# A change to a kernel

A Trainium2 kernel in raw Bass. Each change is traced through the code before it is run; then its result is given, and at the end why.

## The inputs

The reference program's inputs, by name, type and shape:

~~~text
x: float32 [16, 128, 256]
ctx_512: float32 [16, 128, 64]
L0_attn_conv_w: float32 [8192, 1, 4]
L0_attn_w_qkv: float32 [256, 8192]
L0_attn_w_z: float32 [256, 4096]
L0_attn_w_b: float32 [256, 32]
L0_attn_w_a: float32 [256, 32]
L0_attn_w_out: float32 [4096, 256]
L0_attn_dt_bias: float32 [32]
L0_attn_A_log: float32 [32]
L0_attn_norm_w: float32 [128]
L0_ffn_Wr: float32 [256, 7]
L0_ffn_br: float32 [7]
L0_ffn_gate_bias: float32 [7]
L0_ffn_Wup: float32 [7, 256, 256]
L0_ffn_bup: float32 [7, 256]
L0_ffn_Wgate: float32 [7, 256, 256]
L0_ffn_bgate: float32 [7, 256]
L0_ffn_Wdown: float32 [7, 256, 256]
L0_ffn_bdown: float32 [7, 256]
L0_ffn_Wsu: float32 [256, 256]
L0_ffn_bsu: float32 [256]
L0_ffn_Wsg: float32 [256, 256]
L0_ffn_bsg: float32 [256]
L0_ffn_Wsd: float32 [256, 256]
L0_ffn_bsd: float32 [256]
~~~

## The kernel

This version passes the check below. Parts that the changes do not touch are left out, as marked.

~~~python
import concourse.bass as bass
from concourse import mybir
from contextlib import ExitStack
B, S, H = 16, 128, 256
HV, HK = 32, 16
NSTEP = 4 * HK
LAG3, LAG4 = 9, 10
EARLY = 8
SLOTS = 10
RING = 12
# ... lines 11 to 17 stand in the diff
Q_ST, Q_AG, Q_RS = 96, 192, 224
Q_MX, Q_RC, Q_XO = 256, 288, 320
# ... lines 20 to 25 left out
cst xt_ps x_raw x_hi x_lo ba_ps ab pos e_ab u_ab ln_u inv_u a_exp sp gcum gcum_sb hj gt_ps gt_sb
hi_kq lo_kq hi_v lo_v hi_z lo_z wo_scaled
# ... lines 28 to 41 stand in the diff
RAMP_DVE = "s0 S6 s1 S7 W4 E0 s2 w0 Z W6 X0 s4 s3 s5 w2 E1 X1"
LAST_PE = "s0 s1 s2 S6 S7 W3 W4 n V0 w0 W7 W6 T0 s3 W5 s4 s5 w1 w2 V1 s6 T1 s7 w3 w4 v0 w6 w7 r0 t0 w5 r1 v1"
LAST_ACT = "s0 W3 S6 S7 s1 W7 s2 W5 s4 s3 w1 s5 n w3 s6 s7 w7 r0 w5"
# ... lines 45 to 50 left out
def mixed_steps(first, ramp, last, order):
    for b in range(B + 5):
        e0 = 2 * (b - 5)
        for step in (order if b >= RAMP else last if b == RAMP - 1 else ramp if b else first).split():
            kind, i = step[0], int(step[-1]) if step[-1].isdigit() else 0
            back = 2 if kind == "Z" else kind in "SWVETXA"
            if kind in "swvetxSWVETXAZ":
                if 0 <= b - back < B and not (b == 1 and step in ("S6", "S7")):
# ... lines 59 to 64 stand in the diff
                yield kind, b + 1, 0
            elif step in ("r0", "r1", "p0", "p1", "p2") and 4 <= b <= B and b % 4 == 0:
                yield step, b // 4 - 1, 0
            elif step in ("r2", "r3", "r4") and 5 <= b <= B + 1 and b % 4 == 1:
                yield step, b // 4 - 1, 0
            elif kind in "ugd" and b >= 5:
                yield kind, e0 + (step[1] == "b"), i
            elif kind in "fh" and b >= 5 and e0 % 8 == 6:
                yield kind, e0 // 8, i
            elif kind == "H" and b >= 6 and e0 % 8 == 0:
                yield "h", e0 // 8 - 1, i
    yield "h", 3, 1
# ... lines 77 to 83 stand in the diff
N_SCORE, N_WTR = nth(PE_STEPS, "s", range(8)), nth(PE_STEPS, "w", range(8))
# ... lines 85 to 92 left out
def decoder_layer(nc, x, ctx_kv, conv_w, w_qkv, w_z, w_b, w_a, w_out, dt_bias, a_log, norm_w,
# ... lines 94 to 101 left out
    with st:
        width = {}
        def sb(name, *dims):
            n = 1
            for d in dims:
                n *= d
            t = st.enter_context(nc.sbuf_tensor(name, [128, n], f32))
            width[name] = n
            return t
        def at(t, off, dims, p0=0, pn=128):
            w = width[t.name]
            return bass.AP(t, p0 * w + off, [[w, pn]] + [list(d) for d in dims])
# ... lines 114 to 116 left out
        def ps(i, off=0, dims=((1, 512),), p0=0, pn=128):
            return at(PS[i], off, dims, p0, pn)
        sem = {k: st.enter_context(nc.semaphore("s_" + k)) for k in SEMS}
# ... lines 120 to 129 left out
        Y = sb("Y", B, H)
# ... lines 131 to 134 left out
        WO = sb("WO", 2, 256)
        EB = sb("EB", 3, 2, 4, 128)
        A1 = sb("A1", 2, 4, 128)
        A2 = sb("A2", 2, 4, 128)
        Q2 = sb("Q2", 2, 4, 128)
        SZ = sb("SZ", 2, 4, 2, 128)
        DL = sb("DL", 8, 128)
# ... lines 142 to 146 left out
        CW = sb("CW", 64, 4)
        IDN = sb("IDN", 128)
        TRI = sb("TRI", 128)
# ... lines 150 to 155 stand in the diff
            width[name] = n
            return t
        with ExitStack() as first:
            BP = sbr("BP", SLOTS * 2048, f32, stack=first)
            XH, XL = sbr("XH", 4096, stack=first), sbr("XL", 4096, stack=first)
            WH, WL = sbr("WH", 1536, stack=first), sbr("WL", 1536, stack=first)
# ... lines 162 to 170 left out
        full = [[1, 1024]]
        idn = at(IDN, 0, [[1, 128]])
        one = at(SM, C_ONE, [[1, 1]])
        pr8 = range(8)
        def q(off, dims, p0=0, pn=128):
            return at(A1, off, dims, p0, pn)
        def kq_buf(n):
            return A2 if n < 8 and n % 2 else A1
        def z_half(m, i):
# ... lines 180 to 187 stand in the diff
            return at(TTF, (u % 2) * 1024 + off, dims, p0, pn)
        def raw(e8, off=0, n=1024):
# ... lines 190 to 208 left out
        with nc.Block() as block:
            @block.sync
            def _(sp):
# ... lines 212 to 234 left out
                def load_z(hk):
                    if hk:
                        sp.wait_ge(sem["lo_z"], hk)
                    else:
                        sp.wait_ge(sem["ba_ps"], 2)
                    sp.dma_start(at(WR, W_Z, [[256, 2], [1, 256]]),
# ... lines 241 to 247 stand in the diff
                    j, g = divmod(n, 4)
                    sp.wait_ge(sem["bp"], 4 * n + 4)
                    if j >= 2:
                        sp.wait_ge(sem["ld_xb"], 16 * (j - 1))
                    for c in range(4):
                        sp.dma_start(x_scr[j % 2, c, 8 * g:8 * g + 8].rearrange("i s t -> s i t"),
                                     slot(n, 32 * c, [[256, 8], [1, 32]], 32 * c, 32)).then_inc(sem["st_x"], 16)
# ... lines 255 to 282 left out
                        sp.wait_ge(sem["d_mm"], 2 * (m - 2) + 2)
# ... lines 284 to 288 left out
                def load_rows(n):
                    hk, g = divmod(n, 4)
                    if n >= 3:
                        sp.wait_ge(sem["bp"], 4 * (n - 3) + 4)
# ... lines 293 to 301 left out
                        sp.wait_ge(sem["o_mm"], 2 * (NSTEP - 10) + 2)
# ... lines 303 to 357 left out
                        sp.wait_ge(sem["bp"], 4 * NSTEP)
# ... lines 359 to 370 left out
                sp.wait_ge(sem["o_mm"], 2 * NSTEP)
# ... lines 372 to 391 left out
            def _(pool):
# ... lines 393 to 397 left out
                def split_lo(name, off, j):
                    pool.wait_ge(sem["hi_" + name], j + 1)
                    pool.tensor_tensor(at(WL, off, [[1, 512]]), at(WR, off, [[1, 512]]), at(WH, off, [[1, 512]]).bitcast(f32),
                                       ALU.subtract).then_inc(sem["lo_" + name], 1)
                def x1_pow(g):
# ... lines 403 to 408 stand in the diff
                    if hk == 0:
                        pool.wait_ge(sem["ld_small"], 96)
                    pool.tensor_scalar(w, w, at(SM, C_NW, [[1, 1]]), 1.0, ALU.mult, ALU.mult).then_inc(sem["wo_scaled"], 1)
                def decay(n):
                    hk, g = divmod(n, 4)
# ... lines 414 to 429 left out
                        pool.wait_ge(sem["d_mm"], 2 * NSTEP)
# ... lines 431 to 455 left out
                for n in range(NT):
                    m, k = n - LAG3, n - LAG4
                    vn = m + 1
                    s1, s3, sv = n < NSTEP, 0 <= m < NSTEP, 0 <= vn < NSTEP
# ... lines 460 to 465 left out
                    if s3 and m % 4 == 3 and m + 1 < NSTEP:
                        split_lo("z", W_Z, m // 4 + 1)
                    if n < EARLY:
# ... lines 469 to 480 stand in the diff
                        decay(n + 2)
# ... lines 482 to 485 left out
                    if m == NSTEP - 1:
# ... lines 487 to 504 stand in the diff
                        if j >= 2:
                            pool.wait_ge(sem["vv"], 4 * (4 * j - 4))
                        pool.tensor_tensor(at(SM, C_SK + (j % 2) * 16, [[4, 4], [1, 4]]), at(SM, C_NK, [[4, 4], [1, 4]]),
                                           at(SM, C_PH, [[0, 4], [1, 4]]), ALU.pow).then_inc(sem["sk"], 1)
                    if NSTEP - 4 <= k < NSTEP - 2:
                        x1_pow(k % 4)
                    if m == NSTEP - 2:
                        mk = q(Q_MK, [[1, 16]])
                        pool.wait_ge(sem["bp"], 4 * NSTEP)
# ... lines 514 to 522 left out
                        for c, half in ((3, 8), (4, 4)):
                            pool.wait_ge(sem["cc"], c)
                            pool.tensor_tensor(q(Q_MK, [[1, half]]), q(Q_MK, [[1, half]]), q(Q_MK + half, [[1, half]]),
                                               ALU.add).then_inc(sem["cc"], 1)
                        for j in range(7):
                            pool.memset(q(Q_W8 + j, [[1, 1]]), 8.0 - j)
                        pool.memset(q(Q_P, [[1, 64]]), 1.0).then_inc(sem["cc"], 1)
# ... lines 530 to 535 stand in the diff
                        for kt in range(2):
                            pool.wait_ge(sem["x2_hi"], 2 * a + kt + 1)
                            if a >= 2:
                                pool.wait_ge(sem["up"], 16 * (a - 1))
                            elif a:
                                pool.wait_ge(sem["o_mm"], 2 * NSTEP)
                            pool.tensor_tensor(x2_lo(a, kt * 512, 512), at(Q2, kt * 512, [[1, 512]]),
                                               x2_hi(a, kt * 512, 512).bitcast(f32), ALU.subtract).then_inc(sem["x2_lo"], 1)
# ... lines 544 to 559 left out
            def _(act):
# ... lines 561 to 565 left out
                        act.wait_ge(sem["v_proj"], 8 * j)
                    if j and name == "z":
                        act.wait_ge(sem["z_mm"], 8 * j)
                    act.activation(at(WH, off, [[1, 512]]), at(WR, off, [[1, 512]]), ACT.Copy).then_inc(sem["hi_" + name], 1)
                def kq_tap3(n):
# ... lines 571 to 573 left out
                        act.wait_ge(sem["sq"], back + 1)
                    if n == 0:
                        act.wait_ge(sem["ld_small"], 96)
                    for i, tile in enumerate((HK + n // 4, n // 4)):
                        act.wait_ge(sem["kq_proj"], 2 * n + 1 + i)
                        act.activation(at(kq_buf(n), i * 512, [[1, 512]]), ps(i), ACT.Copy,
                                       scale=at(CW, tile * 4 + 3, [[1, 1]])).then_inc(sem["kq_tap3"], 1)
                def decay_exp(n):
                    act.wait_ge(sem["dec"], 2 * n + 2)
                    act.activation(at(EB, (n % 3) * 1024, full), at(EB, (n % 3) * 1024, full), ACT.Exp).then_inc(sem["dec_exp"], 1)
                def v_tap3(n, i):
                    if n:
                        act.wait_ge(sem["v_tr"], 2 * n)
                    elif i == 0:
                        act.wait_ge(sem["kq_mm"], 2 * 7 + 2)
                        act.wait_ge(sem["sq"], 7 + 1)
# ... lines 590 to 612 stand in the diff
                        act.wait_ge(sem["score"], max(N_SCORE[b - 2, i] for i in pr8))
                    if b == 0:
                        act.wait_ge(sem["inv"], INV_OPS * HK)
                    act.activation(at(X, (b % 2) * 256, [[1, 256]]), ps(t_bank(b), 0, [[1, 256]]), ACT.Copy,
                                   scale=8.0 ** -0.5).then_inc(sem["x1_T"], 1)
                    if b >= 2:
                        act.wait_ge(sem["kb"], 2 * (b - 1))
                    act.activation(at(X, 512 + (b % 2) * 256, [[1, 256]]), ps(t_bank(b), 256, [[1, 256]]), ACT.Copy).then_inc(sem["x1_T"], 1)
# ... lines 621 to 625 left out
                        act.wait_ge(sem["o_mm"], 2 * (NSTEP - 9 + e8) + 2)
                    for part in range(2):
                        act.activation(halves(e8, part * 1024, 512).bitcast(f32r), raw(e8, part * 512, 512), ACT.Copy).then_inc(sem["raw_hi"], 1)
                def u2_copy(n):
# ... lines 630 to 632 left out
                    act.activation(at(U2, 0, [[1, 512]], 64, 64), ps(7, 0, [[1, 512]], 64, 64), ACT.Copy,
                                   scale=-1.0).then_inc(sem["u2_sb"], 1)
# ... lines 635 to 650 left out
                for h in range(2):
                    act.wait_ge(sem["ln_u"], h + 1)
                    act.activation(at(DL, h * 512, [[1, 512]]), at(X, h * 512, [[1, 512]]), ACT.Exp, scale=-1.0).then_inc(sem["inv_u"], 1)
                for n in range(NT):
# ... lines 655 to 660 stand in the diff
                        act.wait_ge(sem["u1"], vn + 1)
# ... lines 662 to 669 stand in the diff
                    if sv:
                        act.wait_ge(sem["tt64"], vn + 1)
                        for i in range(2):
                            act.activation(tt(vn, 32 + 64 * i, [[128, 8], [1, 32]], 64 * i, 32),
                                           ps(6 + i, 0, [[32, 8], [1, 32]], 64 * i, 32), ACT.Copy).then_inc(sem["tt64_sb"], 1)
# ... lines 675 to 701 left out
                    if s3:
                        act.wait_ge(sem["tt128"], m + 1)
                        act.activation(tt(m, 64, [[128, 8], [1, 64]], 0, 64), ps(6, 0, [[64, 8], [1, 64]], 0, 64),
                                       ACT.Copy).then_inc(sem["tt128_sb"], 1)
# ... lines 706 to 711 left out
                    if n == 0:
# ... lines 713 to 725 stand in the diff
                            decay_exp(n + 2)
                    if sv:
                        act.wait_ge(sem["v_conv"], 6 * vn + 6)
# ... lines 729 to 735 stand in the diff
                    if EARLY <= n and n + 1 < NSTEP:
                        kq_tap3(n + 1)
                    if sv:
                        act.wait_ge(sem["sk"], vn // 4 + 1)
                        if m >= 0:
                            act.wait_ge(sem["d_mm"], 2 * m + 2)
                        for b in range(4):
                            act.wait_ge(sem["v_tr"], 2 * vn + 1 + b // 2)
# ... lines 744 to 750 stand in the diff
                    if m in (NSTEP - 3, NSTEP - 2):
                        act.wait_ge(sem["ld_ctx"], 16)
                        act.wait_ge(sem["o_mm"], 2 * (NSTEP - 5) + 2)
                        for g in range(2 * (m - NSTEP + 3), 2 * (m - NSTEP + 3) + 2):
                            act.activation(at(CX, 8 * g, [[32, 128], [1, 8]]), at(TI, 0, [[8, 128], [1, 8]]),
# ... lines 756 to 763 stand in the diff
                            act.wait_ge(sem["w_tr"], N_WTR[a - 1, i])
# ... lines 765 to 799 left out
                            act.wait_ge(sem["bias_T"], 1)
# ... lines 801 to 809 left out
            def _(dve):
# ... lines 811 to 824 left out
                def inverse(j):
# ... lines 826 to 840 left out
                    for s in (2, 4, 8):
# ... lines 842 to 859 left out
                        for it in range(min(nb, s)):
                            if nb <= s:
                                o, xo, to = it * s ** 3, it * blk + s * 33, it * s * s
                                dims = ([[s * s, s], [s, s], [1, s]], [[0, s], [32, s], [1, s]], [[s, s], [1, s], [0, s]])
                            else:
                                o, xo, to = it * s * s, s * 33, it * s
# ... lines 866 to 902 left out
                def pump(room):
                    nonlocal spare
                    spare = min(spare, 0.0) + room * rate
                    while spare > 0 and under_way:
                        cost = next(under_way[0], 0)
                        if cost == 0:
# ... lines 909 to 915 stand in the diff
                        t = dve.bn_stats(q(Q_ST + 6 * b, [[1, 6]]), y_row(b))
# ... lines 917 to 965 left out
                spl = sem["sp"]
# ... lines 967 to 996 left out
                def products(n, h):
                    dve.wait_ge(sem["dec_exp"], n + 1)
                    if n >= SLOTS:
                        dve.wait_ge(sem["o_mm"], 2 * (n - SLOTS) + 2)
                    dve.wait_ge(sem["kq_mm"], 2 * n + 1 + h)
                    for v in range(2):
                        dve.tensor_tensor(slot(n, h * 1024 + v * 256, [[512, 2], [128, 2], [1, 128]]),
# ... lines 1004 to 1019 stand in the diff
                        if n:
                            dve.wait_ge(sem["nq_tr"], n // 4)
                        dve.tensor_copy(at(NQR, 0, [[1, 128]]), ps(3, 0, [[1, 128]])).then_inc(sem["nq_row"], 1)
                    else:
                        dve.wait_ge(sem["nq_row"], n)
                        dve.tensor_tensor(at(NQR, 0, [[1, 128]]), at(NQR, 0, [[1, 128]]), ps(3, 0, [[1, 128]]),
                                          ALU.add).then_inc(sem["nq_row"], 1)
# ... lines 1027 to 1033 left out
                                      ALU.add, ALU.mult).then_inc(sem["nq"], 1)
# ... lines 1035 to 1040 left out
                for n in range(NT):
                    m, k = n - LAG3, n - LAG4
                    vn = m + 1
                    s1, s3, s4, sv = n < NSTEP, 0 <= m < NSTEP, 0 <= k < NSTEP, 0 <= vn < NSTEP
# ... lines 1045 to 1053 left out
                        norm_rows(n - 1)
# ... lines 1055 to 1060 stand in the diff
                    if n % 4 == 0 and 4 <= n <= NSTEP:
                        under_way.append(inverse(n // 4 - 1))
# ... lines 1063 to 1074 left out
                        decay_base(1)
                    pump(500)
# ... lines 1077 to 1085 stand in the diff
                    if s3:
                        gate(m, 1)
# ... lines 1088 to 1096 left out
                        dve.tensor_copy(q(0, [[1, 32]]), ps(3, 0, [[1, 32]])).then_inc(sem["bias_T"], 1)
# ... lines 1098 to 1102 left out
                def top(f, c):
# ... lines 1104 to 1108 left out
                    dve.tensor_tensor(r(Q_T), r(Q_T), q(Q_W8, [[0, 4], [1, 7]]), ALU.mult).then_inc(rt, 1)
# ... lines 1110 to 1114 left out
                    dve.scalar_tensor_tensor(r(Q_BG), r(f), NEG, r(Q_BG), ALU.mult, ALU.add).then_inc(rt, 1)
# ... lines 1116 to 1127 stand in the diff
                        apply_x1(i - 1)
# ... lines 1129 to 1224 left out
            def _(pe):
                def three(out, sa, sb_, ma, mb, kt):
                    pe.matmul(out, sa, ma, start=(kt == 0), stop=False)
                    pe.matmul(out, sa, mb, start=False, stop=False)
                    return pe.matmul(out, sb_, ma, start=False, stop=(kt == 1))
                def proj(bank, off, g):
                    for kt in range(2):
                        w, xo = off + kt * 256, kt * 2048 + g * 512
                        t = three(ps(bank), at(WH, w, [[1, 128]]), at(WL, w, [[1, 128]]), at(XH, xo, [[1, 512]]),
                                  at(XL, xo, [[1, 512]]), kt)
                    return t
# ... lines 1236 to 1245 left out
                            pe.wait_ge(sem["v_conv"], 6 * vn + 5 + i)
# ... lines 1247 to 1251 left out
                def norms(n):
                    pe.wait_ge(sem["sq"], n + 1)
                    pe.wait_ge(sem["bp"], 4 * n + 4)
                    if n % 4 == 0 and n:
                        pe.wait_ge(sem["nq"], n // 4)
                    for half in range(2):
                        for b in range(4):
                            t = pe.matmul(ps(3, 0, [[1, 128]], 32 * b, 32), at(PICK, 31 - n % 4 - 4 * (1 - half), [[1, 32]]),
                                          at(Q2, half * 512 + b * 128, [[1, 128]]), start=(half == 0), stop=(half == 1))
                    t.then_inc(sem["nq_mm"], 1)
# ... lines 1262 to 1270 stand in the diff
                    pe.wait_ge(*free[bank])
                    for kt in range(2):
# ... lines 1273 to 1296 left out
                def decay_sums(h):
                    pe.wait_ge(sem["sp"], 6 * h + 6)
                    pe.matmul(ps(6, h * 256, [[1, 256]]), at(TRI, 0, [[1, 128]]), at(TM, h * 512, [[1, 256]]),
                              start=True, stop=True).then_inc(sem["gcum"], 1)
                    pe.wait_ge(sem["gcum_sb"], h + 1)
# ... lines 1302 to 1318 stand in the diff
                    if n + LAG3 - 1 < NSTEP:
                        pe.wait_ge(sem["kq_conv"], 6 * (n + LAG3 - 1) + 5 + i)
# ... lines 1321 to 1353 stand in the diff
                def u2(n, pr):
                    return pe.matmul(ps(7, pr * 64, [[1, 64]], 64, 64), slot(n, pr * 256 + 64, [[1, 64]], 0, 64),
                                     at(TA, pr * 64, [[1, 64]], 0, 64), start=True, stop=True)
# ... lines 1357 to 1366 stand in the diff
                        t = pe.matmul(ps(4 + i, j * 128, [[1, 128]]), tt(m, pr * 128, [[1, 128]]), at(VV, pr * 128, [[1, 128]]),
                                      start=True, stop=True)
                    t.then_inc(sem["d_mm"], 1)
                def outputs(m, i):
                    pe.wait_ge(sem["delta"], 2 * m + 1 + i)
# ... lines 1372 to 1384 stand in the diff
                    m, k = n - LAG3, n - LAG4
                    vn = m + 1
                    s1, s3, s4, sv = n < NSTEP, 0 <= m < NSTEP, 0 <= k < NSTEP, 0 <= vn < NSTEP
                    if s3:
                        z_proj(m, 0)
                    if sv:
                        pe.wait_ge(sem["ld_ta"], 48 * (vn + 1))
                        if m >= 1:
                            pe.wait_ge(sem["og"], 2 * m)
                        for pr in pr8:
                            for i in range(2):
                                r0 = 64 * i
# ... lines 1397 to 1399 left out
                    if n < EARLY:
# ... lines 1401 to 1408 stand in the diff
                        for pr in pr8:
                            t = pe.matmul(ps(6, 256 + pr * 32, [[1, 32]], 32, 32), tt(vn, pr * 128 + 32, [[1, 32]], 32, 32),
                                          at(U1, pr * 32, [[1, 32]], 32, 32), start=True, stop=True)
                        t.then_inc(sem["t64"], 1)
                        for pr in pr8:
                            for i in range(2):
                                r0 = 32 + 64 * i
# ... lines 1416 to 1428 left out
                    if s3:
                        pe.wait_ge(sem["u2_sb"], m + 1)
                    for pr in pr8:
# ... lines 1432 to 1435 left out
                        if sv:
# ... lines 1437 to 1452 stand in the diff
                                    pe.wait_ge(sem["nq"], n // 4)
                            t = pe.matmul(ps(2 + b // 2, (b % 2) * 256, [[1, 256]]), at(buf, b * 128, [[1, 128]]),
                                          at(buf, b * 128, [[512, 2], [1, 128]]), start=True, stop=True)
# ... lines 1456 to 1464 stand in the diff
                        deltas(m, 1)
                    if n >= EARLY:
                        kq_proj(n + 1)
                    if sv:
                        pe.wait_ge(sem["v_silu"], vn + 1)
                        for b in range(4):
                            if b % 2 == 0 and s3:
                                pe.wait_ge(sem["delta"], 2 * m + 1 + b // 2)
# ... lines 1473 to 1475 left out
                                t.then_inc(sem["v_tr"], 1)
# ... lines 1477 to 1483 left out
                    if m == NSTEP - 2:
                        pe.wait_ge(sem["ld_c"], 144)
                        pe.wait_ge(sem["nq"], HK)
                        for c in range(4):
# ... lines 1488 to 1499 stand in the diff
                            pe.wait_ge(sem["kb"], 2 * a + 2)
# ... lines 1501 to 1614 left out
~~~

## The check

Each version is built for the chip and then run in the instruction-level simulator with its race detector on. The run must end, and the outputs must be finite and agree with the reference within bounds. A version can fail by a data race, a semaphore race, a deadlock, NaN or inf, wrong values, a read of memory that it has not written, or a refusal by the build. The simulator fills memory that was never written with NaN and refuses most reads of bytes that still belong to an earlier tile.

## Change 1, to the kernel above

~~~diff
--- before.py
+++ after.py
@@ -11,7 +11,7 @@
 NT = NSTEP + LAG4
 NEG = -1.0e30
 C_ONE, C_NW, C_M2, C_MQ, C_M1, C_PH, C_MH = 0, 1, 2, 3, 7, 9, 13
-C_NK, C_R2, C_SK, C_NQ, C_SS, C_RR, C_XS = 24, 212, 144, 48, 96, 112, 128
+C_NK, C_R2, C_SK, C_NQ, C_RR, C_XS = 24, 212, 144, 48, 112, 128
 C_DT, C_AL = 144, 176
 W_KQ, W_V, W_Z = 0, 512, 1024
 Q_BUP, Q_BGT, Q_WR, Q_BR, Q_GB, Q_W8, Q_MK = 0, 16, 32, 48, 56, 64, 72
@@ -28,14 +28,14 @@
 kq_proj kq_tap3 kq_conv kq_silu sq nq_mm nq_row nq_tr nq nk r2 rk sk kq_mm bp
 dec dec_exp inv
 zeros u1 u1_sb t64 t64_sb tt64 tt64_sb u2 u2_sb tt128 tt128_sb
-z_mm z_silu v_proj v_tap3 v_conv v_silu v_tr vv d_mm delta o_mm og ss xs rr on on_tr on_T out_mm y_add
+z_mm z_silu v_proj v_tap3 v_conv v_silu v_tr vv d_mm delta o_mm og og_sq og_mm og_row og_tr xs rr out_mm y_v0 y_v1 y_add
 ln_x1 ln_pow x1 cc bias_tr bias_T ctx_rep x1_tr x1_T kb
 score smax exp w_tr wt_act wt_dve pv ot_sb o_tr att ln0 pow0 x2 ln1 pow1 x3
 x2_tr x2_T x2_hi x2_lo gate_mm route route_exp p_tr p_T bias_mm y_bias
 up u u_hi u_lo gate g_silu glu down y_exp""".split()
 RAMP = 5
 FIRST_PE = "s0 s2 s1 n o2 o0 s3 s4 s5 w0 o1 s6 s7 w1 w2"
-FIRST_ACT = "s0 s1 s2 o0 n s3 s4 w1 s5 s6 s7"
+FIRST_ACT = "s0 s1 s2 o2 n s3 s4 s5 o1 w1 s6 s7"
 FIRST_DVE = "s0 s1 s2 o0 s3 s4 s5 w0 o1 s6 w2 s7"
 RAMP_PE = "s0 s1 s2 n S6 S7 W3 W4 V0 w0 W6 T0 W7 s3 s4 s5 W5 w2 V1 w1 T1"
 RAMP_ACT = "s0 W3 S6 S7 s1 W7 s2 W5 n s3 w1 s4 s5"
@@ -59,6 +59,8 @@
                     yield "a" if kind == "Z" else kind.lower(), b - back, i
             elif kind == "o" and b == 0:
                 yield kind, NSTEP - 1, i
+            elif kind == "y" and b == 0:
+                yield kind, NSTEP - 2 + i, 0
             elif kind == "O" and b == RAMP + 1:
                 yield "o", NSTEP - 1, i
             elif kind == "n" and b + 1 < B:
@@ -77,7 +79,7 @@
 PE_STEPS = list(mixed_steps(FIRST_PE, RAMP_PE, LAST_PE, PE_ORDER))
 ACT_STEPS = list(mixed_steps(FIRST_ACT, RAMP_ACT, LAST_ACT, ACT_ORDER))
 DVE_STEPS = list(mixed_steps(FIRST_DVE, RAMP_DVE, LAST_DVE, DVE_ORDER))
-POOL_STEPS = list(mixed_steps("n o0", "n X1", "n X1 r0",
+POOL_STEPS = list(mixed_steps("y0 n o0 y1", "n X1", "n X1 r0",
                               "X1 n ua0 r0 ua1 ub0 ub1 f0 O1 f1"))
 def nth(steps, kind, parts):
     return {(b, i): n for n, (_, b, i) in enumerate([s for s in steps if s[0] == kind and s[2] in parts], 1)}
@@ -150,6 +152,7 @@
         SM = sb("SM", 244)
         PICK = sb("PICK", 63)
         NQR = sb("NQR", 128)
+        RRW = sb("RRW", 128)
         RK = sb("RK", 32)
         def sbr(name, n, dt=f32r, stack=st):
             t = stack.enter_context(nc.sbuf_tensor(name, [128, n], dt))
@@ -180,8 +183,10 @@
             return at(SZ, (m % 2) * 1024 + i * 512, [[1, 512]])
         def slot(n, off, dims, p0=0, pn=128):
             return at(BP, (n % SLOTS) * 2048 + off, dims, p0, pn)
-        def on_buf(k):
-            return A2 if k == NSTEP - 2 else DL
+        def by_batch(t, off, i):
+            return at(t, off + i * 256, [[128, 2], [512, 2], [1, 128]])
+        def o_bank(k, b):
+            return 6 + b % 2 if k >= NSTEP - 2 else 4 + b
         def y_row(b):
             return at(Y, b * 256, [[1, 256]])
         def tt(u, off, dims, p0=0, pn=128):
@@ -241,7 +246,7 @@
                                  w_z[:, hk * 256:hk * 256 + 256].rearrange("(k p) n -> p k n", p=128)).then_inc(sem["ld_z"], 16)
                 def load_wo(hk):
                     if hk:
-                        sp.wait_ge(sem["out_mm"], 8 * hk)
+                        sp.wait_ge(sem["out_mm"], 16 * hk)
                     sp.dma_start(at(WO, 0, [[256, 2], [1, 256]]),
                                  w_out[hk * 256:hk * 256 + 256, :].rearrange("(v p) n -> p v n", p=128)).then_inc(sem["ld_wo"], 16)
                 def store_x(n):
@@ -403,6 +408,11 @@
                     pool.wait_ge(sem["ln_x1"], 3 * g + 3)
                     pool.tensor_tensor(q(Q_RS + 4 * g, [[1, 4]]), q(Q_RS + 4 * g, [[1, 4]]), at(SM, C_MH, [[1, 4]]),
                                        ALU.pow).then_inc(sem["ln_pow"], 1)
+                def y_add(k):
+                    yo = at(Y, 4 * (k % 4) * 256, full)
+                    pool.wait_ge(sem["y_v0"], 4 * k + 4)
+                    pool.wait_ge(sem["y_v1"], 4 * k + 4)
+                    pool.tensor_tensor(yo, yo, at(Q2, 0, full), ALU.add).then_inc(sem["y_add"], 1)
                 def scale_wo(hk):
                     w = at(WO, 0, [[1, 512]])
                     pool.wait_ge(sem["ld_wo"], 16 * (hk + 1))
@@ -469,12 +479,6 @@
                         decay(n + 1)
                         if n in (2, 6):
                             split_lo("kq", W_KQ, n // 4 + 1)
-                    if s1:
-                        buf = kq_buf(n)
-                        pool.wait_ge(sem["kq_silu"], n + 1)
-                        if n:
-                            pool.wait_ge(sem["nq_mm"], n)
-                        pool.tensor_tensor(at(Q2, 0, full), at(buf, 0, full), at(buf, 0, full), ALU.mult).then_inc(sem["sq"], 1)
                     if 0 < k < NSTEP and k % 4 == 0:
                         scale_wo(k // 4)
                     if EARLY - 1 <= n and n + 2 < NSTEP:
@@ -487,18 +491,23 @@
                         pool.wait_ge(sem["ld_ctx"], 16)
                         pool.tensor_copy(at(EB, 0, [[9, 128], [1, 8]]), at(TI, 0, [[8, 128], [1, 8]])).then_inc(sem["cc"], 1)
                         block_keys(0)
-                    if s3:
-                        xs, rr, szp = at(SM, C_XS, [[1, 8]]), at(SM, C_RR, [[1, 8]]), at(SZ, (m % 2) * 1024, [[128, 8], [1, 128]])
-                        xs2 = at(SM, C_XS, [[2, 4], [1, 2]])
-                        pool.wait_ge(sem["ss"], 2 * m + 2)
-                        pool.tensor_scalar(xs, at(SM, C_SS, [[1, 8]]), 1.0 / 128, 1.0, ALU.mult, ALU.mult).then_inc(sem["xs"], 1)
-                        pool.wait_ge(sem["xs"], 2 * m + 1)
-                        pool.wait_ge(sem["nq"], m // 4 + 1)
-                        pool.tensor_tensor(xs2, xs2, at(SM, C_NQ + (m % RING) * 4, [[1, 4], [0, 2]]), ALU.add).then_inc(sem["xs"], 1)
-                        pool.wait_ge(sem["xs"], 2 * m + 2)
-                        pool.tensor_tensor(rr, xs, at(SM, C_MH, [[1, 8]]), ALU.pow).then_inc(sem["rr"], 1)
-                        pool.wait_ge(sem["rr"], m + 1)
-                        pool.tensor_tensor(szp, szp, at(SM, C_RR, [[1, 8], [0, 128]]), ALU.mult).then_inc(sem["on"], 1)
+                    if 0 <= k < NSTEP:
+                        pool.wait_ge(sem["xs"], k + 1)
+                        if k:
+                            pool.wait_ge(sem["y_v0"], 4 * k)
+                            pool.wait_ge(sem["y_v1"], 4 * k)
+                        pool.tensor_tensor(at(SM, C_RR, [[1, 8]]), at(SM, C_XS, [[1, 8]]), at(SM, C_MH, [[1, 8]]),
+                                           ALU.pow).then_inc(sem["rr"], 1)
+                    if 0 <= k < NSTEP - 2:
+                        y_add(k)
+                    if s1:
+                        buf = kq_buf(n)
+                        pool.wait_ge(sem["kq_silu"], n + 1)
+                        if n:
+                            pool.wait_ge(sem["nq_mm"], n)
+                        if 0 <= k:
+                            pool.wait_ge(sem["y_add"], k + 1)
+                        pool.tensor_tensor(at(Q2, 0, full), at(buf, 0, full), at(buf, 0, full), ALU.mult).then_inc(sem["sq"], 1)
                     if n % 4 == 0 and 4 <= n <= NSTEP:
                         j = n // 4 - 1
                         pool.wait_ge(sem["nk"], j + 1)
@@ -530,6 +539,8 @@
                 for kind, a, i in POOL_STEPS:
                     if kind == "n":
                         block_keys(a)
+                    elif kind == "y":
+                        y_add(a)
                     elif kind == "o":
                         x1_pow(2 + i)
                     elif kind == "r0":
@@ -590,23 +601,25 @@
                     act.wait_ge(sem["v_proj"], 2 * n + 1 + i)
                     act.activation(at(A2, i * 512, [[1, 512]]), ps(i), ACT.Copy,
                                    scale=at(CW, (32 + 2 * (n // 4) + i) * 4 + 3, [[1, 1]])).then_inc(sem["v_tap3"], 1)
-                def on_T(k, i):
-                    act.wait_ge(sem["on_tr"], 2 * k + 1 + i)
-                    act.wait_ge(sem["o_mm"], 2 * k + 2)
-                    act.activation(at(on_buf(k), i * 512, [[1, 512]]), ps(4 + i), ACT.Copy).then_inc(sem["on_T"], 1)
+                def y_head(k):
+                    act.wait_ge(sem["rr"], k + 1)
+                    act.wait_ge(sem["nq_mm"], min(k + LAG4, NSTEP))
+                    if k:
+                        act.wait_ge(sem["y_add"], k)
+                    for b in range(4):
+                        act.wait_ge(sem["out_mm"], 4 * k + b + 1)
+                        act.activation(at(Q2, b * 256, [[1, 256]]), ps(o_bank(k, b), 256, [[1, 256]]), ACT.Copy,
+                                       scale=at(SM, C_RR + 2 * b + 1, [[1, 1]])).then_inc(sem["y_v1"], 1)
                 def z_silu(m, i):
                     if i == 0 and m >= 2:
-                        act.wait_ge(sem["on_tr"], 2 * (m - 2) + 2)
+                        act.wait_ge(sem["out_mm"], 4 * (m - 2) + 4)
                     act.wait_ge(sem["z_mm"], 2 * m + 1 + i)
                     act.activation(z_half(m, i), ps(4 + i), ACT.Silu).then_inc(sem["z_silu"], 1)
                 def squares(m, i):
                     act.wait_ge(sem["og"], 2 * m + 1 + i)
-                    if i == 0 and m:
-                        act.wait_ge(sem["xs"], 2 * m)
-                    for pr in range(4 * i, 4 * i + 4):
-                        t = act.activation(at(DL, pr * 128, [[1, 128]]), at(SZ, (m % 2) * 1024 + pr * 128, [[1, 128]]),
-                                           ACT.Square, accum_out=at(SM, C_SS + pr, [[1, 1]]))
-                    t.then_inc(sem["ss"], 1)
+                    act.wait_ge(sem["o_mm"], 2 * m + 1 + i)
+                    act.activation(at(DL, i * 512, [[256, 2], [128, 2], [1, 128]]), by_batch(SZ, (m % 2) * 1024, i),
+                                   ACT.Square).then_inc(sem["og_sq"], 1)
                 def x1_T(b):
                     act.wait_ge(sem["x1_tr"], b + 1)
                     if b >= 2:
@@ -655,6 +668,8 @@
                     m, k = n - LAG3, n - LAG4
                     vn, wn = m + 1, m + 2
                     s1, s3, s4, sv = n < NSTEP, 0 <= m < NSTEP, 0 <= k < NSTEP, 0 <= vn < NSTEP
+                    if s3 and m:
+                        squares(m - 1, 1)
                     if n % 4 == 3 and EARLY <= n and n + 1 < NSTEP:
                         split_hi("kq", W_KQ, n // 4 + 1)
                     if sv:
@@ -662,8 +677,11 @@
                         for i in range(2):
                             act.activation(at(U1, 0, [[1, 256]], 32 + 64 * i, 32), ps(6 + i, 0, [[1, 256]], 32 + 64 * i, 32), ACT.Copy,
                                            scale=-1.0).then_inc(sem["u1_sb"], 1)
-                    if s3 and m:
-                        squares(m - 1, 1)
+                    if s4:
+                        act.wait_ge(sem["og_mm"], k + 1)
+                        if k:
+                            act.wait_ge(sem["og_tr"], k)
+                        act.activation(at(RRW, 0, [[1, 128]]), ps(2, 0, [[1, 128]]), ACT.Copy).then_inc(sem["og_row"], 1)
                     if s1:
                         act.wait_ge(sem["kq_conv"], 6 * n + 6)
                         act.activation(at(kq_buf(n), 0, full), at(kq_buf(n), 0, full), ACT.Silu).then_inc(sem["kq_silu"], 1)
@@ -713,13 +731,11 @@
                         decay_exp(0)
                     if n < EARLY:
                         decay_exp(n + 1)
-                    if s4 and k < NSTEP - 1:
-                        on_T(k, 0)
+                    if s4 and k < NSTEP - 2:
+                        y_head(k)
                     if 0 <= wn < NSTEP and wn % 4 == 0:
                         act.wait_ge(sem["inv"], INV_OPS * (wn // 4 + 1))
                         act.activation(at(TM, 0, [[1, 32], [32, 32]]), at(TI, 0, [[32, 32], [1, 32]]), ACT.Copy).then_inc(sem["tn"], 1)
-                    if s4 and k < NSTEP - 1:
-                        on_T(k, 1)
                     if EARLY <= n and n % 2 == 0 and n + 1 < NSTEP:
                         decay_exp(n + 1)
                         if n + 2 < NSTEP:
@@ -729,7 +745,7 @@
                         act.activation(at(A2, 0, full), at(A2, 0, full), ACT.Silu).then_inc(sem["v_silu"], 1)
                     if s3:
                         if s4:
-                            act.wait_ge(sem["out_mm"], 2 * k + 2 if m < NSTEP - 1 else 2 * k)
+                            act.wait_ge(sem["og_mm"], k + 1)
                         for i in range(2):
                             act.wait_ge(sem["d_mm"], 2 * m + 1 + i)
                             act.activation(at(DL, i * 512, [[1, 512]]), ps(4 + i), ACT.Copy).then_inc(sem["delta"], 1)
@@ -744,7 +760,6 @@
                             act.activation(at(VV, b * 256, [[1, 256]]), ps(4 + b // 2, (b % 2) * 256, [[1, 256]]), ACT.Copy,
                                            scale=at(SM, C_SK + (vn % 8) * 4 + b, [[1, 1]])).then_inc(sem["vv"], 1)
                     if s3:
-                        act.wait_ge(sem["o_mm"], 2 * m + 2)
                         squares(m, 0)
                     if m == NSTEP - 1:
                         squares(m, 1)
@@ -756,8 +771,7 @@
                                            ACT.Copy).then_inc(sem["ctx_rep"], 1)
                 for kind, a, i in ACT_STEPS:
                     if kind == "o":
-                        on_T(a, 0)
-                        on_T(a, 1)
+                        y_head(a + 1 - i)
                     elif kind == "s":
                         act.wait_ge(sem["smax"], N_MAX[a, i])
                         if a:
@@ -909,7 +923,7 @@
                             under_way.pop(0)
                         spare -= cost
                 def norm_x1(g):
-                    dve.wait_ge(sem["y_add"], 2 * (NSTEP - 4 + g) + 2)
+                    dve.wait_ge(sem["y_add"], NSTEP - 4 + g + 1)
                     if g == 0:
                         dve.wait_ge(sem["kq_mm"], 2 * NSTEP)
                     for b in range(4 * g, 4 * g + 4):
@@ -1004,16 +1018,28 @@
                                           ps(2 + h, 0, [[256, 2], [128, 2], [1, 128]]),
                                           at(EB, (n % 3) * 1024 + v * 512 + h * 256, [[128, 2], [0, 2], [1, 128]]),
                                           ALU.mult).then_inc(sem["bp"], 1)
-                def y_add(k, i):
-                    yo = at(Y, (4 * (k % 4) + 2 * i) * 256, [[1, 512]])
-                    dve.wait_ge(sem["out_mm"], 2 * k + 1 + i)
+                def y_head(k):
+                    dve.wait_ge(sem["rr"], k + 1)
                     if k >= 4:
-                        dve.wait_ge(sem["y_add"], 2 * (k - 4) + 1 + i)
-                    dve.tensor_tensor(yo, yo, ps(7 - i), ALU.add).then_inc(sem["y_add"], 1)
+                        dve.wait_ge(sem["y_add"], k - 3)
+                    for b in range(4):
+                        yo = y_row(4 * (k % 4) + b)
+                        dve.wait_ge(sem["out_mm"], 4 * k + b + 1)
+                        dve.scalar_tensor_tensor(yo, ps(o_bank(k, b), 0, [[1, 256]]), at(SM, C_RR + 2 * b, [[1, 1]]), yo,
+                                                 ALU.mult, ALU.add).then_inc(sem["y_v0"], 1)
                 def gate(m, i):
-                    dve.wait_ge(sem["z_silu"], 2 * m + 1 + i)
+                    z = at(SZ, (m % 2) * 1024 + i * 256, [[512, 2], [1, 256]])
+                    dve.wait_ge(sem["z_silu"], 2 * m + 2)
                     dve.wait_ge(sem["o_mm"], 2 * m + 1 + i)
-                    dve.tensor_tensor(z_half(m, i), z_half(m, i), ps(6 + i), ALU.mult).then_inc(sem["og"], 1)
+                    dve.tensor_tensor(z, z, ps(6 + i, 0, [[256, 2], [1, 256]]), ALU.mult).then_inc(sem["og"], 1)
+                def mean_squares(k):
+                    dve.wait_ge(sem["og_tr"], k + 1)
+                    dve.wait_ge(sem["nq"], k // 4 + 1)
+                    if k:
+                        dve.wait_ge(sem["rr"], k)
+                    dve.scalar_tensor_tensor(at(SM, C_XS, [[2, 4], [1, 2]]), ps(2, 128, [[32, 4], [1, 2]]), 1.0 / 128,
+                                             at(SM, C_NQ + (k % RING) * 4, [[1, 4], [0, 2]]), ALU.mult,
+                                             ALU.add).then_inc(sem["xs"], 1)
                 def norm_rows(n):
                     dve.wait_ge(sem["nq_mm"], n + 1)
                     if n % 4 == 0:
@@ -1055,6 +1081,8 @@
                     if n % 4 == 0 and 4 <= n <= NSTEP:
                         norm_sums(n // 4 - 1)
                     pump(2500)
+                    if s4:
+                        mean_squares(k)
                     pump(1560)
                     if sv:
                         v_tap(vn, 1)
@@ -1077,9 +1105,7 @@
                     if n % 4 == 3:
                         pump(50000)
                     if s4 and k < NSTEP - 2:
-                        y_add(k, 0)
-                    if s4 and k < NSTEP - 2:
-                        y_add(k, 1)
+                        y_head(k)
                     pump(2000)
                     if s3:
                         gate(m, 0)
@@ -1116,12 +1142,10 @@
                 for kind, a, i in DVE_STEPS:
                     if kind == "o" and i == 0:
                         apply_x1(1)
-                        y_add(a - 1, 0)
-                        y_add(a - 1, 1)
+                        y_head(a - 1)
                         norm_x1(2)
                     elif kind == "o" and i == 1:
-                        y_add(a, 0)
-                        y_add(a, 1)
+                        y_head(a)
                     elif kind == "o" and i == 2:
                         norm_x1(3)
                     elif kind == "o":
@@ -1262,9 +1286,23 @@
                 def norms_tr(j):
                     pe.wait_ge(sem["nq_row"], 4 * j + 4)
                     pe.transpose(ps(3, 128, [[1, 128]]), at(NQR, 0, [[1, 128]]), idn).then_inc(sem["nq_tr"], 1)
+                def og_sums(k):
+                    pe.wait_ge(sem["og_sq"], 2 * k + 2)
+                    if k + LAG4 <= NSTEP:
+                        pe.wait_ge(sem["bp"], 4 * (k + LAG4))
+                    for v in range(2):
+                        for b in range(4):
+                            t = pe.matmul(ps(2, 0, [[1, 128]], 32 * b, 32), at(PICK, 31 - v, [[1, 32]]),
+                                          at(DL, (2 * b + v) * 128, [[1, 128]]), start=(v == 0), stop=(v == 1))
+                    t.then_inc(sem["og_mm"], 1)
+                def og_sums_tr(k):
+                    pe.wait_ge(sem["og_row"], k + 1)
+                    if k:
+                        pe.wait_ge(sem["xs"], k)
+                    pe.transpose(ps(2, 128, [[1, 128]]), at(RRW, 0, [[1, 128]]), idn).then_inc(sem["og_tr"], 1)
                 free = {0: (sem["v_conv"], 6 * NSTEP - 1), 1: (sem["v_conv"], 6 * NSTEP),
-                        2: (sem["bp"], 4 * NSTEP - 2), 3: (sem["bias_T"], 1), 4: (sem["on_T"], 2 * NSTEP - 1),
-                        5: (sem["on_T"], 2 * NSTEP), 6: (sem["y_add"], 2 * NSTEP), 7: (sem["y_add"], 2 * NSTEP)}
+                        2: (sem["xs"], NSTEP), 3: (sem["bias_T"], 1), 4: (sem["delta"], 2 * NSTEP - 1),
+                        5: (sem["delta"], 2 * NSTEP), 6: (sem["y_add"], NSTEP), 7: (sem["y_add"], NSTEP)}
                 def x1_tr(b):
                     bank = t_bank(b)
                     pe.wait_ge(sem["x1"], b + 1)
@@ -1302,17 +1340,11 @@
                     for c in range(2):
                         t = pe.transpose(ps(7, h * 256 + c * 128, [[1, 128]]), at(TM, h * 512 + 256 + c * 128, [[1, 128]]), idn)
                     t.then_inc(sem["gt_ps"], 1)
-                def z_proj(m, i):
-                    hk, g = divmod(m, 4)
-                    if g == 0 and i == 0:
-                        pe.wait_ge(sem["lo_z"], hk + 1)
-                    pe.wait_ge(sem["vv"], 4 * m + 2 + 2 * i)
-                    for b in range(2):
-                        for kt in range(2):
-                            xo, w = kt * 2048 + (4 * g + 2 * i + b) * 128, W_Z + kt * 256
-                            t = three(ps(4 + i, b * 256, [[1, 256]]), at(XH, xo, [[1, 128]]), at(XL, xo, [[1, 128]]),
-                                      at(WH, w, [[1, 256]]), at(WL, w, [[1, 256]]), kt)
-                    t.then_inc(sem["z_mm"], 1)
+                def z_proj(m, v):
+                    if m % 4 == 0 and v == 0:
+                        pe.wait_ge(sem["lo_z"], m // 4 + 1)
+                    pe.wait_ge(sem["vv"], 4 * m + 2 + 2 * v)
+                    proj(4 + v, W_Z + 128 * v, m % 4).then_inc(sem["z_mm"], 1)
                 def v_proj(n, i):
                     if n % 4 == 0 and i == 0:
                         pe.wait_ge(sem["lo_v"], n // 4 + 1)
@@ -1321,33 +1353,28 @@
                     else:
                         pe.wait_ge(sem["v_conv"], 6 * (n - 1) + 5 + i)
                     proj(i, W_V + 128 * i, n % 4).then_inc(sem["v_proj"], 1)
-                def on_tr(k, i):
-                    if i == 0:
-                        pe.wait_ge(sem["on"], k + 1)
-                    if k + 1 < NSTEP:
-                        pe.wait_ge(sem["z_silu"], 2 * (k + 1) + 1 + i)
-                    else:
-                        pe.wait_ge(sem["delta"], 2 * NSTEP)
-                    for j in range(4):
-                        t = pe.transpose(ps(4 + i, j * 128, [[1, 128]]), at(SZ, (k % 2) * 1024 + (4 * i + j) * 128, [[1, 128]]), idn)
-                    t.then_inc(sem["on_tr"], 1)
-                def out_proj(k, i):
-                    if k % 4 == 0 and i == 0:
+                def out_proj(k):
+                    if k % 4 == 0:
                         pe.wait_ge(sem["wo_scaled"], k // 4 + 1)
-                    pe.wait_ge(sem["on_T"], 2 * k + 1 + i)
-                    if k + 2 >= NSTEP:
-                        pe.wait_ge(sem["og"], 2 * NSTEP - i)
-                        if k + 1 == NSTEP:
-                            pe.wait_ge(sem["y_add"], 2 * (k - 1) + 1 + i)
-                    elif i == 0:
-                        pe.wait_ge(sem["u2_sb"], k + 3)
-                    else:
-                        pe.wait_ge(sem["tt128_sb"], k + 2)
-                    for b in range(2):
+                    pe.wait_ge(sem["og"], 2 * k + 2)
+                    if k >= NSTEP - 2:
+                        pe.wait_ge(sem["og"], 2 * NSTEP)
+                        pe.wait_ge(sem["y_v0"], 4 * k)
+                        pe.wait_ge(sem["y_v1"], 4 * k)
+                    for b in range(4):
+                        if k >= NSTEP - 2 and b >= 2:
+                            pe.wait_ge(sem["y_v0"], 4 * k + b - 1)
+                            pe.wait_ge(sem["y_v1"], 4 * k + b - 1)
+                        elif k < NSTEP - 2 and b < 2:
+                            pe.wait_ge(sem["z_silu"], 2 * (k + 1) + 1 + b)
+                        elif k < NSTEP - 2 and b == 2:
+                            pe.wait_ge(sem["tt128_sb"], k + 2)
+                        elif k < NSTEP - 2:
+                            pe.wait_ge(sem["u2_sb"], k + 3)
                         for v in range(2):
-                            t = pe.matmul(ps(7 - i, b * 256, [[1, 256]]), at(on_buf(k), (4 * i + 2 * b + v) * 128, [[1, 128]]),
-                                          at(WO, v * 256, [[1, 256]]), start=(v == 0), stop=(v == 1))
-                    t.then_inc(sem["out_mm"], 1)
+                            t = pe.matmul(ps(o_bank(k, b), v * 256, [[1, 256]]), at(SZ, (k % 2) * 1024 + v * 512 + b * 128, [[1, 128]]),
+                                          at(WO, v * 256, [[1, 256]]), start=True, stop=True)
+                        t.then_inc(sem["out_mm"], 1)
                 def tt128(m, pr):
                     return pe.matmul(ps(6, pr * 64, [[1, 64]], 0, 64), at(U2, pr * 64, [[1, 64]], 64, 64),
                                      tt(m, pr * 128 + 64, [[1, 64]], 64, 64), start=True, stop=True)
@@ -1357,10 +1384,10 @@
                 def deltas(m, i):
                     if i == 0:
                         pe.wait_ge(sem["tt128_sb"], m + 1)
-                    if m:
-                        pe.wait_ge(sem["on_T"], 2 * (m - 1) + 1 + i)
-                    else:
-                        pe.wait_ge(sem["z_silu"], 2 * m + 1 + i)
+                    pe.wait_ge(sem["z_silu"], 2 * m + 1 + i)
+                    if 0 < m < NSTEP - 1:
+                        pe.wait_ge(sem["y_v0"], 4 * (m - 1) + 1 + i)
+                        pe.wait_ge(sem["y_v1"], 4 * (m - 1) + 1 + i)
                     pe.wait_ge(sem["vv"], 4 * m + 2 + 2 * i)
                     for j in range(4):
                         pr = 4 * i + j
@@ -1372,13 +1399,14 @@
                     if m == NSTEP - 1 and i == 0:
                         pe.wait_ge(sem["tt128_sb"], m + 1)
                     elif 0 < m < NSTEP - 1:
-                        pe.wait_ge(sem["y_add"], 2 * (m - 1) + 2 - i)
+                        pe.wait_ge(sem["y_v0"], 4 * (m - 1) + 3 + i)
+                        pe.wait_ge(sem["y_v1"], 4 * (m - 1) + 3 + i)
                     elif m == 0 and i:
                         pe.wait_ge(sem["u2_sb"], m + 2)
                     for j in range(4):
                         pr = 4 * i + j
-                        t = pe.matmul(ps(6 + i, j * 128, [[1, 128]]), slot(m, pr * 256 + 128, [[1, 128]]), at(DL, pr * 128, [[1, 128]]),
-                                      start=True, stop=True)
+                        t = pe.matmul(ps(6 + i, (j % 2) * 256 + (j // 2) * 128, [[1, 128]]), at(DL, pr * 128, [[1, 128]]),
+                                      slot(m, pr * 256 + 128, [[1, 128]]), start=True, stop=True)
                     t.then_inc(sem["o_mm"], 1)
                 decay_sums(0)
                 for n in range(NT):
@@ -1401,8 +1429,12 @@
                         kq_proj(n + 1)
                     if 1 <= n <= NSTEP:
                         norms(n - 1)
+                    if s4:
+                        og_sums(k)
                     if s3:
                         z_proj(m, 1)
+                    if s4:
+                        og_sums_tr(k)
                     if sv:
                         pe.wait_ge(sem["ld_tt"], 64 * (vn + 1))
                         pe.wait_ge(sem["u1_sb"], 2 * vn + 2)
@@ -1437,16 +1469,14 @@
                             t = u2(vn, pr)
                             if pr == 7:
                                 t.then_inc(sem["u2"], 1)
-                    if s4 and k < NSTEP - 1:
-                        on_tr(k, 0)
-                    if s4 and k < NSTEP - 1:
-                        on_tr(k, 1)
                     if s1:
                         buf = kq_buf(n)
                         pe.wait_ge(sem["kq_silu"], n + 1)
                         for b in range(4):
                             if n and b % 2 == 0:
                                 pe.wait_ge(sem["bp"], 4 * (n - 1) + 2 + b)
+                            if s4 and b == 0:
+                                pe.wait_ge(sem["xs"], k + 1)
                             if n and b == 2:
                                 pe.wait_ge(sem["nq_row"], n)
                                 if n % 4 == 0:
@@ -1456,9 +1486,7 @@
                             if b % 2:
                                 t.then_inc(sem["kq_mm"], 1)
                     if s4 and k < NSTEP - 2:
-                        out_proj(k, 0)
-                    if s4 and k < NSTEP - 2:
-                        out_proj(k, 1)
+                        out_proj(k)
                     if s3:
                         deltas(m, 0)
                     if s3:
@@ -1488,12 +1516,8 @@
                             t = pe.transpose(ps(3, c * 8, [[1, 8]]), at(TM, 256 + 128 * c, [[1, 128]], 0, 8), at(IDN, 0, [[1, 8]], 0, 8))
                         t.then_inc(sem["bias_tr"], 1)
                 for kind, a, i in PE_STEPS:
-                    if kind == "o" and i == 0:
-                        on_tr(a, 0)
-                        on_tr(a, 1)
-                    elif kind == "o":
-                        out_proj(a + 1 - i, 0)
-                        out_proj(a + 1 - i, 1)
+                    if kind == "o" and i:
+                        out_proj(a + 1 - i)
                     elif kind == "s":
                         row = 32 * (i % 4)
                         if i == 0:
~~~

### Trace

1. The hunks, in order.
- Constants: `C_SS` goes. Semaphores: `ss on on_tr on_T` go; `og_sq og_mm og_row og_tr y_v0 y_v1` come. `FIRST_ACT` and the Pool first order gain `o2`, `o1`, `y0`, `y1`.
- `RRW` (128 words) is added. `by_batch` and `o_bank` replace `on_buf`.
- `load_wo` counts 16 `out_mm` per group.
- Pool: `y_add` on Y and Q2; `rr` moves; the `sq` product moves after `y_add`.
- ACT: `y_head` (PSUM to Q2), `squares` into DL by batch, and a copy of bank 2 to RRW.
- DVE: `y_head`, a re-laid `gate`, `mean_squares`.
- PE: `og_sums` and `og_sums_tr` in bank 2, transposed `z_proj`, one `out_proj` over banks 4 to 7, `deltas` and `outputs` waits, `free`.

2. Layout of z. `proj(4 + v, W_Z + 128 * v, m % 4)` puts [channel, 4x128 tokens] in bank 4+v, and `z_silu` copies it to SZ at v*512. `outputs` writes `(j % 2) * 256 + (j // 2) * 128` with pr=4i+j, so v=j%2 and b=2i+j//2. `gate` reads that bank as [[256,2],[1,256]] against SZ at i*256 with step 512, giving element v*512+b*128 on both sides. Swapping DL to stationary turns [t,v] into [v,t]. Each gate half spans both v, and the changed wait `z_silu >= 2m+2` covers that.

3. The norm. `squares` writes DL in order (b,v,t), at (2b+v)*128, and `og_sums` reads exactly that offset. `PICK` at 31-v selects row v, so row 32b+v holds the sum. The transpose puts it in column 32b+v, and `ps(2, 128, [[32, 4], [1, 2]])` picks those up. XS is ordered 2b+v. `y_head` uses C_RR+2b on DVE and +1 on ACT, matching `out_proj`'s v*256 halves. The row scale commutes with the projection. Values agree.

4. Accumulation bits: do the starts hurt? In `og_sums` each quadrant b opens at v=0 and closes at v=1, with nothing else starting there between. `out_proj` starts both halves with `start=True` in one bank. The second clears the first's bits but, as the Trainium skill's PSUM page says, not its data, and nothing adds later.

5. Bank 2. At n=10, k=0, `og_sums(0)` waits `bp >= 40`, so products 0..9 have left bank 2. RRW's copy waits `og_mm >= 1`; the transpose waits `og_row >= 1`; `kq_mm` at b=0 waits `xs >= 1`. At n=65 there is no `bp` wait: can `og_sums(55)` write while `mean_squares(54)` reads? `og_sq >= 112` needs `squares(55,1)`, hence `gate(55,1)`, which DVE issues after `mean_squares(54)` in its strict FIFO. The wait chain closes it.

6. DL. Delta m overwrites the squares of k=m-1 after `og_mm >= k+1`. Squares of half i overwrite delta half i after `o_mm >= 2m+1+i`. SZ of m-2 is reused after `out_mm >= 4(m-2)+4`, its last PE reader.

7. Banks 4 to 7 in a middle step, k=20, m=21, vn=22. `out_proj(20)` waits `z_silu >= 43` and 44 for banks 4 and 5, `tt128_sb >= 22` for 6, `u2_sb >= 23` for 7. `deltas(21,i)` waits both y_v counters >= 81+i, head b=i; `outputs(21,i)` waits >= 83+i, head b=2+i. All four readers are covered.

8. Ends of those banks. At m=0 `deltas` relies on `z_silu`, and `outputs` on `tt128_sb` or `u2_sb`. At m=63 no u1 wait on `og` runs; could tt128(63) overwrite bank 6 under `gate(62,0)`? `og_sums(62)` precedes it on PE and waits `og_sq >= 126`, which implies `og >= 126`. For k=62 and 63, `o_bank` gives 6,7,6,7; b=2 waits y_v0 and y_v1 >= 4k+1, b=3 >= 4k+2, and both wait `og >= 128`.

9. Q2 is shared by `sq` and `y_head`. ACT writes after `nq_mm >= min(k+10, 64)`, so norms(n-1) has read Q2, and after `y_add >= k`. Pool's `sq(n)` waits `y_add >= k+1`. Y rows reused every four steps wait `y_add >= k-3`. RR is rewritten only after both y_v counts reach 4k; XS after `rr >= k`. No gap appears.

10. Deadlock in a middle step. Pool holds `sq(n)` behind `y_add(k)`, which needs `out_proj(k)` and both `y_head`s. `out_proj(k)` follows `kq_mm(n)`, which needs `kq_silu(n)` and `xs`, neither using `sq(n)`. ACT's `kq_tap3(n+1)` stands after its `y_head(k)`. `u2_copy`'s call is not printed, but every line after the `n == 0` block down to squares is printed without it, so it stands before `y_head`. DVE's `y_head` stands before both gates. No cycle.

11. Deadlock at the tail. Pool at n=73 waits y_v0 and y_v1 >= 252 for rr(63). DVE reaches `y_head(62)` at `o0`, ACT at `o2`, PE at `o2`, each after s0..s2, which need block keys 0 made at n=72. `norm_x1(2)` waits `y_add >= 63`, met at `y0`; x1_pow(2) follows at `o0`. Then PE `o1`, DVE `o1` and ACT `o1` (before `w1`) feed `y1`, giving `y_add` 64 for banks 6 and 7. It drains.

12. Concurrent reads. DVE's `ps(o_bank(k, b), 0, ...)` and ACT's `ps(o_bank(k, b), 256, ...)` both start on `out_mm >= 4k+b+1`, with no order between them. The Trainium skill's PSUM page counts ScalarE-read with VectorE-read in one bank and quadrant as a collision on silicon. The bytes are disjoint and neither access writes, so no data hazard exists. Whether the simulator's detector counts a pair of reads is not settled by the printed lines.

13. Legality. `y_head`'s `scalar_tensor_tensor` has one PSUM tensor, an SBUF tensor and an SBUF pointer scalar. Pool touches SBUF only. All new matmuls pair fp32 with fp32, or the same rounded X and W tiles. Space grows by 512 bytes; semaphores by two. Each new semaphore is incremented by a single engine. `load_wo` at 16*hk equals four steps of four.

14. Weighing: layouts, reuse waits and the tail all close. The riskiest new access is the paired bank read of step 12; `out_mm` orders it after the PE write, and the y_v waits hold off the next write. The forecast is a pass, with a bank-conflict report as the main alternative.

Verdict before the run: it passes the check (chance of passing: 66 in 100).

### Result

The version failed with a data race.

~~~text
PsumBankConflict: PSUM bank conflict (core 0): Activation READ(ps4) and the earlier DVE READ(ps4) both use PSUM bank 4, partitions 0-31, and nothing orders them: the earlier instruction is DVE instruction #267 and engine Activation is only synchronized with DVE instructions through #252.
Prior Instruction I-10270 : DVE TensorScalarPtr wait:S[s_out_mm]>=1 out=[dt.float32@Y_set:[[4096, 128], [1, 256]]] in=[dt.float32@ps4_set:[[512, 128], [1, 256]], dt.float32@SM_set+112:[[244, 128], [1, 1]], dt.float32@Y_set:[[4096, 128], [1, 256]]] op0=AluOpType.mult reverse0=False op1=AluOpType.add reverse1=False apply_transpose=False is_tensor_scalar_addr=False is_scalar_tensor_tensor=True is_tensor_tensor_scan=False negate_second_output=False  update:S[s_y_v0]++1
Current Instruction I-3671 : ACT Activation wait:S[s_out_mm]>=1 out=[dt.float32@Q2_set:[[1024, 128], [1, 256]]] in=[dt.float32@ps4_set+256:[[512, 128], [1, 256]], 0, dt.float32@SM_set+113:[[244, 128], [1, 1]], 0] func=ActivationFunctionType.Copy  update:S[s_y_v1]++1
~~~

## Trying a fix

Step 12 found this fault: DVE's `y_head` read at offset 0 and Activation's at 256, both released by `s_out_mm` >= 1, share ps4. The detector counts reads. Activation should wait for DVE's `y_v0` of that head; `deltas` and `outputs` already wait for it.

~~~diff
--- before.py
+++ after.py
@@ -609,4 +609,5 @@
                     for b in range(4):
                         act.wait_ge(sem["out_mm"], 4 * k + b + 1)
+                        act.wait_ge(sem["y_v0"], 4 * k + b + 1)
                         act.activation(at(Q2, b * 256, [[1, 256]]), ps(o_bank(k, b), 256, [[1, 256]]), ACT.Copy,
                                        scale=at(SM, C_RR + 2 * b + 1, [[1, 1]])).then_inc(sem["y_v1"], 1)
~~~

Each ACT read now follows the DVE read of the same head in banks 4 to 7, the tail's 6, 7, 6, 7 included. DVE's `y_head` never waits for ACT's, and at the tail it precedes `norm_x1(2)`, so no cycle appears in printed lines. What remains is a left-out DVE wait placed before `y_head`, or another conflict or reuse fault that the first report hid. No count or space changes. Chance of passing: 77 in 100.

The patched version passed the check.

The run confirms that one `y_v0` wait orders the pair in all heads and that the drain ends; it was not run on a chip. This cures the fault, gives up the overlap within a head and leaves ACT's `out_mm` wait redundant. "never waits for ACT's" is too wide: `rr` brings `y_v1 >= 4 * k`, and for `k` 62 and 63 the heads `b` 2 and 3 wait, through `out_proj`'s waits and `out_mm`, for `y_v1 >= 4 * k + b - 1`. Each of these waits is for an earlier head, so none closes a cycle. At the tail only `y_head(62)` precedes `norm_x1(2)`; `y_head(63)` follows at `o1`.

## Why change 1 failed

The Trainium skill's PSUM page gives the rule: two engines must not use one bank and quadrant at once, reads against reads and disjoint columns included. Before the change DVE alone read the projection, at `ps(7 - i)`, while ACT's `on_T` read `ps(4 + i)`. A chip would be harmed when the reads overlap, which the shared release allows: the page measured this pairing as `PSUM_COLLISION` with wrong data read.

The trace in hindsight. Step 12 went wrong. It found the exact pair and cited the right rule, then wrote "The bytes are disjoint and neither access writes, so no data hazard exists" and left the detector's view of two reads open. The premises are true, but the page just cited denies the conclusion: the collision holds for disjoint columns of a bank, and colliding readers mostly get wrong data. The result counts two reads as a data race.

The printed code decided it: both `y_head` bodies waited on the same `out_mm` value, and neither waited on `y_v0` or `y_v1` for the current `k`. The patched version adds that wait on the ACT side.

Step 7 is true as far as it goes. "All four readers are covered" holds for PE's next write against the readers, but that step does not test the two readers against each other. Step 14 repeats the slip of step 12 by resting the paired read on `out_mm` and the y_v waits, which order it only against PE's writes.

To carry over. When a change lets two engines access one PSUM bank, as when ScalarE and VectorE share its evacuation, check the two accesses against each other by bank and quadrant: disjoint columns and read-only access do not excuse a missing order.
